# A change to a kernel

A Trainium2 kernel in raw Bass. Each change is traced through the code before it is run; then its result is given, and at the end why.

## The inputs

From the reference program:

~~~python
kernel_name = 'mk_audio_tower_d1_tok_audfeat768_r4_5dee88'
~~~

The reference program's inputs, by name, type and shape:

~~~text
x: float32 [64, 90, 250]
L0_tok_W: float32 [192, 1440]
L0_tok_b: float32 [192]
L0_attn_W_qkv: float32 [192, 576]
L0_attn_b_qkv: float32 [576]
L0_ffn_norm_scale: float32 [192]
L0_ffn_gate_w: float32 [16, 192]
L0_ffn_gate_b: float32 [16]
L0_ffn_mlp1_w: float32 [16, 768, 192]
L0_ffn_mlp1_b: float32 [16, 768]
L0_ffn_mlp2_w: float32 [16, 192, 384]
L0_ffn_mlp2_b: float32 [16, 192]
~~~

## The kernel

This version passes the check below. Parts that the changes do not touch are left out, as marked.

~~~python
from contextlib import ExitStack
import concourse.bass as bass
from concourse import mybir
F32 = mybir.dt.float32
F16 = mybir.dt.float16
I32 = mybir.dt.int32
U32 = mybir.dt.uint32
ALU = mybir.AluOpType
ACT = mybir.ActivationFunctionType
AX = mybir.AxisListType
CLIPS, CHANNELS, PATCH, SEQ = 64, 90, 16, 15
TOKENS = CLIPS * SEQ
# ... lines 13 to 20 stand in the diff
E, K, I = 16, 4, 384
IC = I // 128
SLOTS = 128
SLOT_BITS = 7
MT = TOKENS * K // SLOTS + E - 1
PAIRS = TILES * K
AHEAD = 2
EPS = 1e-5
# ... lines 29 to 44 stand in the diff
            return ctx.enter_context(nc.sbuf_tensor(name, shape, dt))
# ... lines 46 to 55 stand in the diff
        b2_sb = sb("b2_sb", [E, H])
        tokb_sb = sb("tokb_sb", [TT, H])
        vb_sb = sb("vb_sb", [TT, H])
        qkb_sb = sb("qkb_sb", [HK, 4])
        nscale_sb = sb("nscale_sb", [TT, H])
        gateb_sb = sb("gateb_sb", [TT, E])
        ident = sb("ident", [128, 128])
        clip_mask = sb("clip_mask", [TT, TT])
        before = sb("before", [TT, SLOTS], F16)
        ones = sb("ones", [TT, SLOTS], F16)
# ... lines 66 to 77 stand in the diff
        ln2_all = sb("ln2_all", [128, TILES * H])
        ln2 = ln2_all[0:TT, :].rearrange("p (i n) -> p i n", i=TILES)
        bn = sb("bn", [TT, TILES, 6])
        mv = sb("mv", [TT, TILES, 2])
        mv2 = sb("mv2", [TT, TILES, 2])
        var_eps = sb("var_eps", [TT, TILES])
        rstd = sb("rstd", [TT, TILES])
        var2 = sb("var2", [TT, TILES, 2])
        rstd2 = sb("rstd2", [TT, TILES, 2])
# ... lines 87 to 93 left out
        fold_1 = sb("fold_1", [TT, 1])
        int_sb = key_all[:, 0:3 * 160].bitcast(I32).rearrange("p (a n) -> p a n", a=3)
# ... lines 96 to 106 left out
        nh = TILES * K * E
# ... lines 108 to 113 left out
        ev = sb("ev", [TT, TILES, K])
        es = sb("es", [TT, TILES])
        route = sb("route", [TT, TILES, K])
        comb = sb("comb", [TT, TILES, E])
        comb_prod = qkvw[0:TT, 0:K * TILES * E].rearrange("p (k i e) -> p k i e", k=K, i=TILES)
        combT = sb("combT", [E, TILES, TT])
        cnt_i = tokw[0:E, 2 * nh:2 * nh + 2 * TT].bitcast(I32).rearrange("p (a t) -> p a t", a=2)
# ... lines 121 to 124 left out
        ended = sb("ended", [E, MT], F16)
        o = K * TILES * E
# ... lines 127 to 149 stand in the diff
        o = HC * (H + 1)
        ps_fold = bank[3][0:HK, 0:o].rearrange("p (c n) -> p c n", c=HC)
# ... lines 152 to 158 left out
        late = [bank[int(i < TILES - 1)] for i in range(TILES)]
        ps_tT = [late[i][0:HK, 0:HC * TT].rearrange("p (c t) -> p c t", c=HC) for i in range(TILES)]
# ... lines 161 to 182 stand in the diff
        s_const = sem("s_const")
        s_iotas = sem("s_iotas")
        s_emb = sem("s_emb")
        s_h = sem("s_h")
        s_stat = sem("s_stat")
# ... lines 188 to 202 left out
        s_pT = sem("s_pT")
        s_pTc = sem("s_pTc")
# ... lines 205 to 211 stand in the diff
        s_t = sem("s_t")
        s_trow = sem("s_trow")
# ... lines 214 to 226 left out
        s_route = sem("s_route")
        s_comb = sem("s_comb")
        s_cT = sem("s_cT")
        s_cTc = sem("s_cTc")
# ... lines 231 to 236 stand in the diff
        s_own = sem("s_own")
        s_owner = sem("s_owner")
# ... lines 239 to 241 left out
        s_hot = sem("s_hot")
        s_hot_pool = sem("s_hot_pool")
# ... lines 244 to 320 stand in the diff
            def link(ins):
                nonlocal n
                n += 1
# ... lines 324 to 331 stand in the diff
            link(g.memset(clip_mask[:, :], 0.0))
            cm = clip_mask[:, :].rearrange("p (b w) -> p b w", w=SEQ)
            link(g.affine_select(out=cm, in_=cm, compare_op=ALU.is_ge, fill=OFF_CLIP, base=0,
                                 pattern=[[-SEQ, TT // SEQ], [0, SEQ]], channel_multiplier=1))
            g.affine_select(out=cm, in_=cm, compare_op=ALU.is_ge, fill=OFF_CLIP, base=SEQ - 1,
                            pattern=[[SEQ, TT // SEQ], [0, SEQ]], channel_multiplier=-1).then_inc(s_const, 1)
            g.memset(ones[:, :], 1.0).then_inc(s_const, 1)
            link(g.memset(before[:, :], 1.0))
            g.affine_select(out=before[:, :], in_=before[:, :], compare_op=ALU.is_ge, fill=0.0, base=-1,
                            pattern=[[1, SLOTS]], channel_multiplier=-1).then_inc(s_const, 1)
            link(g.memset(lower[:, :, :], float(SLOTS)))
            g.affine_select(out=lower[:, :, :], in_=lower[:, :, :], compare_op=ALU.is_ge, fill=0.0, base=-1,
                            pattern=[[0, TILES], [1, E]], channel_multiplier=-1).then_inc(s_const, 1)
            link(g.memset(upto[:, :], 1.0))
# ... lines 346 to 378 stand in the diff
                    root2(i - 2)
                if i + AHEAD < TILES:
# ... lines 381 to 387 left out
            pool.wait_ge(s_route, 1)
# ... lines 389 to 393 left out
            g.tensor_tensor(comb[:, :, :], comb_prod[:, 0], comb_prod[:, 1], ALU.add).then_inc(s_comb, 1)
            pool.wait_ge(s_pos, 1)
# ... lines 396 to 433 stand in the diff
                    act.wait_ge(s_v, i - 1)
                    act.wait_ge(s_s, i - 1)
                a.copy(hT[:, i % 2], ps_hT).then_inc(s_hTc, 1)
# ... lines 437 to 472 left out
                    copy_hT(i + 1)
            act.wait_ge(s_dv, 1)
# ... lines 475 to 521 stand in the diff
            n = 0
            def link(ins):
                nonlocal n
# ... lines 525 to 544 stand in the diff
                                ALU.subtract, ALU.mult).then_inc(s_hn, 1)
            def scores(i):
# ... lines 547 to 550 left out
                d.scalar_tensor_tensor(out=sm[:, :], in0=ps_s, scalar=v[:, i % 2, H:H + 1], in1=clip_mask[:, :],
                                       op0=ALU.add, op1=ALU.add).then_inc(s_sm, 1)
# ... lines 553 to 574 left out
            def residual_and_pick(i, j):
# ... lines 576 to 578 left out
                d.scalar_tensor_tensor(out=h[:, i, :], in0=ps_o, scalar=rsum[:, i:i + 1], in1=h[:, i, :],
                                       op0=ALU.mult, op1=ALU.add).then_inc(s_h2, 1)
# ... lines 581 to 583 left out
                d.bn_stats(bn[:, i, :], h[:, i, :]).then_inc(s_bn, 1)
# ... lines 585 to 587 left out
                d.bn_aggr(mv2[:, i, :], bn[:, i, :]).then_inc(s_stat2, 1)
# ... lines 589 to 594 stand in the diff
                d.scalar_tensor_tensor(out=uc[:, i % 2, :], in0=h[:, i, :], scalar=mv2[:, i, 0:1],
                                       in1=nscale_sb[:, :], op0=ALU.subtract, op1=ALU.mult).then_inc(s_u, 1)
            def normalise2(i):
                dve.wait_ge(s_rms, i + 1)
                dve.wait_ge(s_u, i + 1)
                d.tensor_scalar(hn[:, i, :], uc[:, i % 2, :], rstd2[:, i, 1:2], None, ALU.mult).then_inc(s_t, 1)
# ... lines 601 to 646 left out
            hots(EARLY, TILES)
# ... lines 648 to 659 stand in the diff
            with nc.allow_low_precision("whole numbers"):
                link(d.tensor_reduce(pos_i[:, 0, :], prod3, AX.X, ALU.add))
# ... lines 662 to 664 left out
            link(d.tensor_copy(pos_hi, pos_i[:, 2, :]))
# ... lines 666 to 671 stand in the diff
            for c in [c for c in range(PAIRS) if c % POOL_EVERY < POOL_EVERY - 1]:
# ... lines 673 to 705 stand in the diff
            def turn_h(i):
# ... lines 707 to 709 left out
                for c in range(HC):
                    ins = t.transpose(ps_hT[:, c, :], hn[:, i, c * HK:(c + 1) * HK], ident[0:TT, 0:TT])
# ... lines 712 to 726 stand in the diff
                        ins = t.matmul(dst, lhs(c), rhs(c), start=(c == 0), stop=(c == HC - 1))
                    return ins
# ... lines 729 to 733 left out
                product(ps_fold_1, lambda c: qkb_sb[:, c:c + 1].to_broadcast([HK, TT]),
                        lambda c: qkb_sb[:, HC + c:HC + c + 1]).then_inc(s_fold, 1)
# ... lines 736 to 781 left out
            def gate(i):
# ... lines 783 to 786 left out
                ins.then_inc(s_gate, 1)
            def count(lo, hi):
                for i in range(lo, hi):
                    ins = t.matmul(ps_cnt, mask[:, i, :], ones[:, 0:TT], start=(i == 0), stop=(i == TILES - 1))
                return ins
            for i in range(AHEAD):
                embed(i)
# ... lines 794 to 800 stand in the diff
                    score(i - 1)
                if i + AHEAD < TILES:
# ... lines 803 to 835 left out
            for n in range(2):
                for i in range(4):
                    ins = t.transpose(ps_cT[n][:, i, :], comb[:, 4 * n + i, :], ident[0:TT, 0:TT])
                ins.then_inc(s_cT, 1)
            def bias2(q):
                pe.wait_ge(s_cTc, q // 2 + 1)
                for i in range(2):
                    ins = t.matmul(ps_b2[q][:, i, :], combT[:, 2 * q + i, :], b2_sb[:, :],
                                   start=True, stop=True)
# ... lines 845 to 851 stand in the diff
                    pe.wait_ge(s_hot, c + K - by_pool)
                    pe.wait_ge(s_hot_pool, by_pool)
                    pe.wait_ge(s_hi_val, c // K + 1)
                ins = t.matmul(ps_rows, lo_hot[:, c, :], hi_val[:, c, :, :],
                               start=(c == 0), stop=(c == PAIRS - 1))
            ins.then_inc(s_rows, 1)
# ... lines 858 to 930 stand in the diff
                                 w[:, 2 * H:].reshape(HC, HK, H)], axis=2).transpose(1, 0, 2),
        "qk_b": a["L0_attn_b_qkv"][:2 * H].reshape(4, HK).transpose(1, 0),
        "v_b": a["L0_attn_b_qkv"][2 * H:].reshape(1, H),
# ... lines 934 to 949 stand in the diff
~~~

## The check

Each version is built for the chip and then run in the instruction-level simulator with its race detector on. The run must end, and the outputs must be finite and agree with the reference within bounds. A version can fail by a data race, a semaphore race, a deadlock, NaN or inf, wrong values, a read of memory that it has not written, or a refusal by the build. The simulator fills memory that was never written with NaN and refuses most reads of bytes that still belong to an earlier tile.

## Change 1, to the kernel above

~~~diff
--- before.py
+++ after.py
@@ -13,8 +13,10 @@
 TILES = 8
 TT = TOKENS // TILES
 FEAT = CHANNELS * PATCH
-FC = 12
-FK = FEAT // FC
+FK = 128
+FC = FEAT // FK
+FR = FEAT - FC * FK
+STRIPS = FK // FR
 H = 192
 HC = 2
 HK = H // HC
@@ -29,16 +31,23 @@
 LIMIT, ALPHA = 7.0, 1.702
 SCALE = 1.0 / float(H) ** 0.5
 OFF_CLIP = -1.0e30
-ROW = H + E
-W1E = HC * 2 * I
-W2E = IC * H
-RING = 3
-UNROLL = 2 * RING
+KA = 128
+KB = H - KA
+ROW = H + KB + E
+BIAS = 2 * I + I
+STAGE = BIAS + 2 * IC
+WE = STAGE + IC * H
+RING = 5
 FIRST = (0, 2, 6, FC)
 EARLY = TILES - 2
+XG = 6
+YS = 6
+GETS = 5
+STAGES = 3
+SKIP = 4096.0
 POOL_EVERY = 3
-def audio_tower_kernel(nc, x, tok_w, tok_b, qkv_w, qk_b, v_b, norm_scale, gate_w, gate_b,
-                       w1, b1, w2, b2, out):
+def audio_tower_kernel(nc, x, x_rem, tok_w, tok_w_rem, tok_b, qkv_w, qk_b, v_b, norm_scale, gate_w, gate_b,
+                       w12, b2, out):
     ctx = ExitStack()
     with ctx:
         def sb(name, shape, dt=F32):
@@ -46,10 +55,10 @@
         def sem(name):
             return ctx.enter_context(nc.semaphore(name))
         t_rows = nc.dram_tensor("t_rows", (TOKENS, ROW), F32).ap()
-        w1_sb = sb("w1_sb", [128, E * W1E])
-        w2_sb = sb("w2_sb", [128, E * W2E])
-        tokw = sb("tokw", [128, FC * H])
-        tokw_sb = tokw[0:FK, :].rearrange("p (c n) -> p c n", c=FC)
+        w_sb = sb("w_sb", [128, E * WE])
+        tokw = sb("tokw", [128, (FC + STRIPS) * H])
+        tokw_sb = tokw[:, 0:FC * H].rearrange("p (c n) -> p c n", c=FC)
+        tokw_rem = tokw[:, FC * H:(FC + STRIPS) * H].rearrange("p (c n) -> p c n", c=STRIPS)
         qkvw = sb("qkvw", [128, HC * (3 * H + 2)])
         qkvw_sb = qkvw[0:HK, :].rearrange("p (c n) -> p c n", c=HC)
         gatew_sb = sb("gatew_sb", [HK, HC, E])
@@ -66,12 +75,13 @@
         iota_e = sb("iota_e", [TT, E])
         iota_s = sb("iota_s", [TT, SLOTS], F16)
         token_id = sb("token_id", [TT, TILES])
-        pad_row = sb("pad_row", [SLOTS, 2])
         lower = sb("lower", [E, TILES, E], F16)
-        eps_sb = sb("eps_sb", [TT, 1])
-        minus_half = sb("minus_half", [TT, 1])
+        minus_half = sb("minus_half", [TT, 2])
+        var_mult = sb("var_mult", [TT, 2])
+        var_add = sb("var_add", [TT, 2])
         uc = sb("uc", [TT, 2, H])
         x_sb = sb("x_sb", [FK, RING * FC * TT])
+        xrem_sb = sb("xrem_sb", [FK, TILES // STRIPS, TT])
         h = sb("h", [TT, TILES, H])
         hn_all = sb("hn_all", [128, TILES * H])
         hn = hn_all[0:TT, :].rearrange("p (i n) -> p i n", i=TILES)
@@ -127,23 +137,30 @@
         pos_i = qkvw[0:TT, o:o + 3 * PAIRS].bitcast(I32).rearrange("p (a c) -> p a c", a=3)
         pos_lo = qkvw[0:TT, o + 3 * PAIRS:o + 4 * PAIRS]
         pos_hi = qkvw[0:TT, o + 4 * PAIRS:o + 5 * PAIRS].bitcast(F16)[:, 0:PAIRS]
-        owner = sb("owner", [1, MT], I32)
+        owner = sb("owner", [1, 2 * MT + 6], I32)
+        counts = sb("counts", [E, 2], F16)
         pad_now = sb("pad_now", [SLOTS, MT])
         get_row = sb("get_row", [SLOTS, MT], U32)
         put_row = sb("put_row", [SLOTS, MT], U32)
-        xg = [hn_all[:, c * ROW:(c + 1) * ROW] for c in range(RING)]
-        ysb = [hn_all[:, RING * ROW + c * H:RING * ROW + (c + 1) * H] for c in range(RING)]
-        weight = sb("weight", [SLOTS, RING])
-        xT = sb("xT", [HK + 1, 2, HC, SLOTS])
-        glu, lin, sig, gs = (ln2_all[:, n * I:(n + 1) * I] for n in range(4))
-        act_a = tokw[:, 2 * nh:2 * nh + I]
-        aT = tokw[:, 2 * nh + I:2 * nh + 2 * I].rearrange("p (c t) -> p c t", c=IC)
+        xg_all = sb("xg_all", [SLOTS, XG * ROW])
+        xg = [xg_all[:, c * ROW:(c + 1) * ROW] for c in range(XG)]
+        ysb = [ln2_all[:, c * H:(c + 1) * H] for c in range(YS)]
         x_ring = x_sb[:, :].rearrange("p (r c t) -> p r c t", r=RING, c=FC)
-        half = x_sb[:, :].bitcast(F16)
         nl = PAIRS * SLOTS
         nr = PAIRS * MT
-        lo_hot = half[:, 0:nl].rearrange("p (c s) -> p c s", c=PAIRS)
-        hi_val = half[:, nl:nl + 2 * nr].rearrange("p (c v m) -> p c v m", c=PAIRS, v=2)
+        o = STAGES * STAGE
+        stage = [x_sb[:, c * STAGE:(c + 1) * STAGE] for c in range(STAGES)]
+        lo = x_sb[:, o:o + nl // 2]
+        lo_hot = x_sb[0:TT, o:o + nl // 2].bitcast(F16).rearrange("p (c s) -> p c s", c=PAIRS)
+        glu = [lo[:, c * I:(c + 1) * I] for c in (0, 1)]
+        gs = [lo[:, (2 + c) * I:(3 + c) * I] for c in (0, 1)]
+        lin = lo[:, 4 * I:5 * I]
+        o += nl // 2
+        xT = [x_sb[:, o + c * 2 * SLOTS:o + (c + 1) * 2 * SLOTS].rearrange("p (c t) -> p c t", c=2) for c in (0, 1)]
+        o = 2 * nh + 2 * TT
+        hi = tokw[:, o:o + nr]
+        hi_val = tokw[0:TT, o:o + nr].bitcast(F16).rearrange("p (c v m) -> p c v m", c=PAIRS, v=2)
+        act_a = [hi[:, c * I:(c + 1) * I] for c in (0, 1)]
         bank = [ctx.enter_context(nc.psum_tensor(f"bank{n}", [128, 512], F32)) for n in range(8)]
         ps_emb = [bank[int(i == 1)][0:TT, 0:H] for i in range(TILES)]
         ps_hT = bank[2][0:HK, 0:HC * TT].rearrange("p (c t) -> p c t", c=HC)
@@ -161,22 +178,24 @@
         ps_gate = [late[i][0:TT, HC * TT:HC * TT + E] for i in range(TILES)]
         ps_end = bank[7][0:E, 0:1]
         ps_owner = bank[7][0:1, 1:1 + MT]
+        ps_first = bank[7][0:1, 1 + MT:1 + 2 * MT]
         ps_rank = bank[4][0:TT, 0:TILES * E]
         ps_cnt = bank[5][0:E, 0:TT]
         ps_rows = bank[6][0:SLOTS, 0:2 * MT]
         ps_cT = [bank[n][0:E, 0:4 * TT].rearrange("p (c t) -> p c t", c=4) for n in (0, 1)]
         ps_b2 = [bank[n][0:TT, 0:2 * H].rearrange("p (c t) -> p c t", c=2) for n in (3, 2, 4, 5)]
-        ps_glu = bank[0][:, 0:I]
-        ps_lin = bank[1][:, 0:I]
-        ps_aT = bank[2][:, 0:IC * SLOTS].rearrange("p (c t) -> p c t", c=IC)
-        ps_xT = bank[3][0:HK, 0:HC * SLOTS].rearrange("p (c t) -> p c t", c=HC)
-        ps_y = bank[4][:, 0:H]
-        s_x = [sem(f"s_x{c}") for c in range(RING)]
+        ps_glu = [bank[n][:, 0:I] for n in (0, 1)]
+        ps_lin = [bank[n][:, 0:I] for n in (7, 2)]
+        ps_xT = bank[6][:, 0:2 * SLOTS].rearrange("p (c t) -> p c t", c=2)
+        ps_y = [bank[n][:, 0:H] for n in (3, 4)]
+        s_x = [sem(f"s_x{c}") for c in range(TILES)]
+        s_xrem = sem("s_xrem")
+        s_wrem = sem("s_wrem")
         s_first = [sem(f"s_first{n}") for n in range(len(FIRST) - 1)]
         s_small = sem("s_small")
         s_qkvw = sem("s_qkvw")
-        s_w1 = sem("s_w1")
-        s_w2 = sem("s_w2")
+        s_w = sem("s_w")
+        s_wone = sem("s_wone")
         N_SMALL = 6
         s_tokb = sem("s_tokb")
         s_pool = sem("s_pool")
@@ -205,7 +224,7 @@
         s_o = sem("s_o")
         s_h2 = sem("s_h2")
         s_stat2 = sem("s_stat2")
-        s_rstd2 = sem("s_rstd2")
+        s_var2 = sem("s_var2")
         s_rms = sem("s_rms")
         s_vb = sem("s_vb")
         s_u = sem("s_u")
@@ -231,6 +250,7 @@
         s_b2 = sem("s_b2")
         s_b2c = sem("s_b2c")
         s_cntc = sem("s_cntc")
+        s_one = sem("s_one")
         s_cnt = sem("s_cnt")
         s_end = sem("s_end")
         s_ended = sem("s_ended")
@@ -244,77 +264,61 @@
         s_rows = sem("s_rows")
         s_table = sem("s_table")
         s_base = sem("s_base")
-        s_got = [sem(f"s_got{c}") for c in range(RING)]
-        s_put = sem("s_put")
+        s_got = [sem(f"s_got{c}") for c in range(XG)]
+        s_put = [sem(f"s_put{c}") for c in range(YS)]
         s_base_out = sem("s_base_out")
-        s_weight = sem("s_weight")
+        s_landed = sem("s_landed")
         s_xT = sem("s_xT")
         s_xTc = sem("s_xTc")
+        s_stage = sem("s_stage")
+        s_up = sem("s_up")
         s_glu = sem("s_glu")
-        s_gluc = sem("s_gluc")
-        s_sig = sem("s_sig")
+        s_silu = sem("s_silu")
         s_lin = sem("s_lin")
-        s_linc = sem("s_linc")
-        s_gs = sem("s_gs")
         s_a = sem("s_a")
-        s_aT = sem("s_aT")
-        s_aTc = sem("s_aTc")
         s_y = sem("s_y")
         s_yc = sem("s_yc")
-        def wait(eng, s, value):
-            if not isinstance(value, int) or value > 0:
-                eng.wait_ge(s, value)
-        def slot_steps(eng, step):
-            whole = (MT - 2) // UNROLL
-            for c in range(UNROLL + 1):
-                step(0, c)
-            with eng.Fori(1, whole) as g:
-                for c in range(1, UNROLL + 1):
-                    step(g, c)
-            for c in range(1, MT - UNROLL * whole):
-                step(whole, c)
+        EXPERTS_EACH = 4
+        def expert_numbers(engine, j):
+            n = min(EXPERTS_EACH, MT - j)
+            return nc.values_load_multi_w_load_instructions(owner[0:1, j:j + n], engines=[engine],
+                                                            min_val=0, max_val=E - 1)[1]
         block = ctx.enter_context(nc.Block())
         @block.sync
         def _(sp):
             for n in range(len(FIRST) - 1):
                 c = slice(FIRST[n], FIRST[n + 1])
-                sp.dma_start(tokw_sb[:, c, :], tok_w[:, c, :]).then_inc(s_first[n], 16)
                 sp.dma_start(x_ring[:, 0, c], x[0][:, c, :]).then_inc(s_first[n], 16)
-            def load_expert(e):
-                sp.dma_start(w1_sb[0:HK, e * W1E:(e + 1) * W1E], w1[e]).then_inc(s_w1, 16)
-                sp.dma_start(w2_sb[:, e * W2E:(e + 1) * W2E], w2[e]).then_inc(s_w2, 16)
-            for i in range(1, TILES):
+            sp.dma_start(xrem_sb[:, :, :], x_rem).then_inc(s_xrem, 16)
+            def load_tile(i):
                 if i >= RING:
                     sp.wait_ge(s_emb, i - RING + 1)
-                sp.dma_start(x_ring[:, i % RING], x[i]).then_inc(s_x[i % RING], 16)
-                if i == 1:
-                    sp.dma_start(tokb_sb[:, :], tok_b.broadcast_to([TT, H])).then_inc(s_tokb, 16)
-                if i == RING - 1:
-                    sp.dma_start(vb_sb[:, :], v_b.broadcast_to([TT, H])).then_inc(s_small, 16)
-                    sp.dma_start(nscale_sb[:, :], norm_scale.broadcast_to([TT, H])).then_inc(s_small, 16)
-                    sp.dma_start(gateb_sb[:, :], gate_b.broadcast_to([TT, E])).then_inc(s_small, 16)
-                    sp.dma_start(qkb_sb[:, :], qk_b).then_inc(s_small, 16)
-                    sp.dma_start(gatew_sb[:, :, :], gate_w).then_inc(s_small, 16)
-                    sp.dma_start(b2_sb[:, :], b2).then_inc(s_small, 16)
-                    sp.dma_start(qkvw_sb[:, :, 0:3 * H + 1], qkv_w).then_inc(s_qkvw, 16)
-                    sp.dma_start(w1_sb[HK:HK + 1, :].rearrange("p (e c n) -> p e c n", e=E, c=HC)[:, :, HC - 1, :],
-                                 b1).then_inc(s_w1, 16)
-                if i >= RING:
-                    for e in range(2 * (i - RING), 2 * (i - RING) + 2):
-                        load_expert(e)
+                sp.dma_start(x_ring[:, i % RING], x[i]).then_inc(s_x[i], 16)
+            def load_expert(e):
+                sp.dma_start(w_sb[:, e * WE:(e + 1) * WE], w12[e]).then_inc(s_w, 16)
+            for i in range(1, RING):
+                load_tile(i)
+            for i in range(RING, TILES):
+                for e in range(2 * (i - RING), 2 * (i - RING) + 2):
+                    load_expert(e)
+                load_tile(i)
             for e in range(2 * (TILES - RING), E):
                 load_expert(e)
             for i in range(TILES):
                 sp.wait_ge(s_t, i + 1)
-                sp.dma_start(t_rows[i * TT:(i + 1) * TT, 0:H], hn[:, i, :]).then_inc(s_trow, 16)
-            sp.wait_ge(s_w2, 16 * E)
-            sp.dma_start(out[TOKENS:TOKENS + SLOTS, :], w2_sb[:, 0:H]).then_inc(s_base_out, 16)
+                rows = t_rows[i * TT:(i + 1) * TT, :]
+                sp.dma_start(rows[:, 0:H], hn[:, i, :]).then_inc(s_trow, 16)
+                sp.dma_start(rows[:, H:H + KB], hn[:, i, KA:H]).then_inc(s_trow, 16)
             sp.wait_ge(s_comb, 1)
-            sp.dma_start(t_rows.rearrange("(i p) n -> p i n", p=TT)[:, :, H:ROW], comb[:, :, :]).then_inc(s_trow, 16)
+            sp.dma_start(t_rows.rearrange("(i p) n -> p i n", p=TT)[:, :, H + KB:ROW],
+                         comb[:, :, :]).then_inc(s_trow, 16)
             sp.wait_ge(s_b2c, 4)
-            sp.dma_start(out[0:TOKENS, :].rearrange("(i p) n -> p i n", p=TT), h[:, :, :]).then_inc(s_base_out, 16)
-            sp.wait_ge(s_base_out, 32)
-            sp.wait_ge(s_put, 16 * MT)
+            sp.dma_start(out.rearrange("(i p) n -> p i n", p=TT), h[:, :, :]).then_inc(s_base_out, 16)
+            sp.wait_ge(s_base_out, 16)
+            sp.sem_inc(s_landed, 1)
+            for j in range(MT):
+                sp.wait_ge(s_put[j % YS], 16 * (j // YS + 1))
+                sp.sem_inc(s_landed, 1)
         @block.gpsimd
         def _(pool):
             n = 0
@@ -324,8 +328,11 @@
                 ins.then_inc(s_pool, 1)
                 pool.wait_ge(s_pool, n)
             g = nc.gpsimd
-            link(g.memset(eps_sb[:, :], EPS))
-            link(g.memset(minus_half[:, :], -0.5))
+            g.memset(minus_half[:, :], -0.5)
+            g.memset(var_mult[:, 0:1], 1.0)
+            g.memset(var_mult[:, 1:2], 1.0 + EPS)
+            g.memset(var_add[:, 0:1], EPS)
+            link(g.memset(var_add[:, 1:2], EPS * EPS))
             link(g.memset(ident[:, :], 0.0))
             g.affine_select(out=ident[:, :], in_=ident[:, :], compare_op=ALU.not_equal, fill=1.0, base=0,
                             pattern=[[-1, 128]], channel_multiplier=1).then_inc(s_const, 1)
@@ -346,33 +353,27 @@
             g.affine_select(out=upto[:, :], in_=upto[:, :], compare_op=ALU.is_ge, fill=0.0, base=0,
                             pattern=[[1, E]], channel_multiplier=-1).then_inc(s_const, 1)
             pool.wait_ge(s_const, 6)
-            g.memset(xT[HK:HK + 1, :, :, :], 1.0).then_inc(s_const, 1)
-            pool.wait_ge(s_const, 7)
             g.iota(int_sb[:, 0, :], pattern=[[1, 160]], base=0, channel_multiplier=0).then_inc(s_iotas, 1)
             g.iota(int_sb[:, 1, 0:TILES], pattern=[[TT, TILES]], base=0, channel_multiplier=1).then_inc(s_iotas, 1)
-            g.iota(int_sb[:, 2, 0:1], pattern=[[1, 1]], base=TOKENS, channel_multiplier=1).then_inc(s_iotas, 1)
             def root(i):
                 pool.wait_ge(s_stat, i + 1)
-                link(g.tensor_tensor(var_eps[:, i:i + 1], mv[:, i, 1:2], eps_sb[:, :], ALU.add))
                 g.tensor_tensor(rstd[:, i:i + 1], var_eps[:, i:i + 1], minus_half[:, 0:1], ALU.pow).then_inc(s_rstd, 1)
             def v_bias(i):
                 pool.wait_ge(s_hn, i + 1)
                 g.tensor_tensor(h[:, i, :], h[:, i, :], vb_sb[:, :], ALU.add).then_inc(s_vb, 1)
             def root2(i):
-                pool.wait_ge(s_stat2, i + 1)
-                link(g.tensor_scalar(var2[:, i, 1:2], mv2[:, i, 1:2], 1.0 + EPS, EPS * EPS, ALU.mult, ALU.add))
-                g.tensor_tensor(rstd2[:, i, 1:2], var2[:, i, 1:2], minus_half[:, 0:1], ALU.pow).then_inc(s_rms, 1)
-                link(g.tensor_tensor(var2[:, i, 0:1], mv2[:, i, 1:2], eps_sb[:, :], ALU.add))
-                g.tensor_tensor(rstd2[:, i, 0:1], var2[:, i, 0:1], minus_half[:, 0:1], ALU.pow).then_inc(s_rstd2, 1)
+                pool.wait_ge(s_var2, i + 1)
+                g.tensor_tensor(rstd2[:, i, :], var2[:, i, :], minus_half[:, :], ALU.pow).then_inc(s_rms, 1)
             def add_norm2(i):
-                pool.wait_ge(s_rstd2, i + 1)
+                pool.wait_ge(s_rms, i + 1)
                 link(g.tensor_scalar(ln2[:, i, :], h[:, i, :], mv2[:, i, 0:1], rstd2[:, i, 0:1],
                                      ALU.subtract, ALU.mult))
                 pool.wait_ge(s_u, i + 1)
                 g.tensor_tensor(h[:, i, :], h[:, i, :], ln2[:, i, :], ALU.add).then_inc(s_base, 1)
+            for i in range(AHEAD):
+                root(i)
             pool.wait_ge(s_small, 16 * N_SMALL)
             for i in range(AHEAD):
-                root(i)
                 v_bias(i)
             for i in range(TILES + 2):
                 if i >= 2:
@@ -396,38 +397,51 @@
             for c in range(POOL_EVERY - 1, PAIRS, POOL_EVERY):
                 g.tensor_scalar(lo_hot[:, c, :], iota_s[:, :], pos_lo[:, c:c + 1], None,
                                 ALU.is_equal).then_inc(s_hot_pool, 1)
-            def gather(m, slot):
-                g.indirect_dma_start(out=xg[slot], out_offset=None, in_=t_rows,
+            def gather(m):
+                g.indirect_dma_start(out=xg[m % XG], out_offset=None, in_=t_rows,
                                      in_offset=bass.IndirectOffsetOnAxis(ap=get_row[:, m:m + 1], axis=0),
-                                     ).then_inc(s_got[slot], 16)
-            def scatter(m, slot):
-                if m > 0:
-                    pool.wait_ge(s_put, 16 * m)
+                                     ).then_inc(s_got[m % XG], 16)
+            def scatter(m):
+                after = pool.value_load(owner[0:1, MT + m:MT + m + 1], min_val=1, max_val=MT + 1)
+                pool.wait_ge(s_yc, m + 1)
+                pool.wait_ge(s_landed, after)
                 g.indirect_dma_start(out=out,
                                      out_offset=bass.IndirectOffsetOnAxis(ap=put_row[:, m:m + 1], axis=0),
-                                     in_=ysb[slot], in_offset=None, compute_op=ALU.add,
-                                     ).then_inc(s_put, 16)
+                                     in_=ysb[m % YS], in_offset=None, compute_op=ALU.add,
+                                     bounds_check=TOKENS - 1, oob_is_err=False,
+                                     ).then_inc(s_put[m % YS], 16)
             pool.wait_ge(s_table, 1)
-            pool.wait_ge(s_trow, 16 * (TILES + 1))
-            for m in range(2):
-                gather(m, m)
+            pool.wait_ge(s_trow, 16 * (2 * TILES + 1))
+            for m in range(GETS):
+                gather(m)
+            pool.wait_ge(s_table, 2)
+            pool.wait_ge(s_owner, 2)
             for j in range(MT):
-                if j + 2 < MT:
+                if j + GETS < MT:
                     if j > 0:
                         pool.wait_ge(s_xT, j)
-                        pool.wait_ge(s_weight, j)
-                    gather(j + 2, (j + 2) % RING)
+                        pool.wait_ge(s_yc, j)
+                    gather(j + GETS)
                 if j > 0:
-                    if j == 1:
-                        pool.wait_ge(s_table, 2)
-                        pool.wait_ge(s_base_out, 32)
-                    pool.wait_ge(s_yc, j)
-                    scatter(j - 1, (j - 1) % RING)
-            pool.wait_ge(s_yc, MT)
-            scatter(MT - 1, (MT - 1) % RING)
+                    scatter(j - 1)
+            scatter(MT - 1)
         @block.scalar
         def _(act):
             a = nc.scalar
+            for n in range(len(FIRST) - 1):
+                c = slice(FIRST[n], FIRST[n + 1])
+                act.dma_start(tokw_sb[:, c, :], tok_w[:, c, :]).then_inc(s_first[n], 16)
+            act.dma_start(tokb_sb[:, :], tok_b.broadcast_to([TT, H])).then_inc(s_tokb, 16)
+            act.wait_ge(s_one, 1)
+            for n in range(STRIPS):
+                act.dma_start(tokw_rem[n * FR:(n + 1) * FR, n, :], tok_w_rem).then_inc(s_wrem, 16)
+            act.dma_start(qkvw_sb[:, :, 0:3 * H + 1], qkv_w).then_inc(s_qkvw, 16)
+            act.dma_start(qkb_sb[:, :], qk_b).then_inc(s_small, 16)
+            act.dma_start(vb_sb[:, :], v_b.broadcast_to([TT, H])).then_inc(s_small, 16)
+            act.dma_start(nscale_sb[:, :], norm_scale.broadcast_to([TT, H])).then_inc(s_small, 16)
+            act.dma_start(gateb_sb[:, :], gate_b.broadcast_to([TT, E])).then_inc(s_small, 16)
+            act.dma_start(gatew_sb[:, :, :], gate_w).then_inc(s_small, 16)
+            act.dma_start(b2_sb[:, :], b2).then_inc(s_small, 16)
             def copy_hT(i):
                 act.wait_ge(s_hT, i + 1)
                 if i >= 2:
@@ -475,47 +489,43 @@
             a.activation(ev[:, :, :], dv[:, :, :], ACT.Exp).then_inc(s_ev, 1)
             for n in range(2):
                 act.wait_ge(s_cT, n + 1)
-                a.copy(combT[:, 4 * n:4 * n + 4, :], ps_cT[n]).then_inc(s_cTc, 1)
+                a.activation(combT[:, 4 * n:4 * n + 4, :], ps_cT[n], ACT.Copy, scale=ALPHA).then_inc(s_cTc, 1)
             act.wait_ge(s_hi, 1)
             for i in range(TILES):
                 c = slice(K * i, K * i + K)
                 a.activation(hi_val[:, c, 0, :], hi_val[:, c, 1, :], ACT.Copy,
                              scale=token_id[:, i:i + 1]).then_inc(s_hi_val, 1)
-            a.activation(sig[:, 0:1], pad_row[:, 0:1], ACT.Sigmoid)
-            act.wait_ge(s_owner, 1)
-            def copy_xT(j, slot, buf):
-                act.wait_ge(s_xT, j + 1)
-                wait(act, s_lin, j - 1)
-                a.copy(xT[0:HK, buf], ps_xT).then_inc(s_xTc, 1)
-                e = act.value_load(owner[0:1, bass.ds(j, 1) if not isinstance(j, int) else slice(j, j + 1)],
-                                   min_val=0, max_val=E - 1)
-                wait(act, s_yc, j + 1 - RING)
-                a.copy(weight[:, slot:slot + 1], xg[slot][:, bass.ds(e + H, 1)]).then_inc(s_weight, 1)
-            def copy_aT(j):
-                act.wait_ge(s_aT, j + 1)
-                wait(act, s_y, j)
-                a.copy(aT[:, :, :], ps_aT).then_inc(s_aTc, 1)
-            def copy_y(j, slot):
+            a.activation(fold_1[:, :], fold_1[:, :], ACT.Silu)
+            act.wait_ge(s_owner, 2)
+            act.wait_ge(s_wone, 1)
+            number = {}
+            def stage_up(j):
+                if j % EXPERTS_EACH == 0:
+                    for n, e in enumerate(expert_numbers(a.engine, j)):
+                        number[j + n] = e
+                if j >= STAGES:
+                    act.wait_ge(s_up, IC * (j - STAGES + 1))
+                a.copy(stage[j % STAGES], w_sb[:, bass.ds(number[j] * WE, STAGE)]).then_inc(s_stage, 1)
+            def silu(j):
+                act.wait_ge(s_glu, j + 1)
+                if j >= 2:
+                    act.wait_ge(s_a, j - 1)
+                a.activation(gs[j % 2], glu[j % 2], ACT.Silu, scale=ALPHA).then_inc(s_silu, 1)
+            def copy_y(j):
                 act.wait_ge(s_y, j + 1)
-                wait(act, s_put, 16 * (j + 1 - RING))
-                act.wait_ge(s_weight, j + 1)
-                a.activation(ysb[slot], ps_y, ACT.Copy, scale=weight[:, slot:slot + 1]).then_inc(s_yc, 1)
-            copy_xT(0, 0, 0)
-            def step(gi, c):
-                j = UNROLL * gi + c
-                first = isinstance(j, int) and j == 0
-                if not first:
-                    copy_aT(j - 1)
-                act.wait_ge(s_gluc, j + 1)
-                wait(act, s_gs, j)
-                a.activation(sig, glu, ACT.Sigmoid, scale=ALPHA).then_inc(s_sig, 1)
-                if not (isinstance(j, int) and j == MT - 1):
-                    copy_xT(j + 1, (c + 1) % RING, (c + 1) % 2)
-                if not first:
-                    copy_y(j - 1, (c - 1) % RING)
-            slot_steps(act, step)
-            copy_aT(MT - 1)
-            copy_y(MT - 1, (MT - 1) % RING)
+                if j >= YS:
+                    act.wait_ge(s_landed, j - YS + 2)
+                a.activation(ysb[j % YS], ps_y[j % 2], ACT.Copy,
+                             scale=xg[j % XG][:, bass.ds(number[j] + H + KB, 1)]).then_inc(s_yc, 1)
+            for j in range(STAGES - 1):
+                stage_up(j)
+            for j in range(MT):
+                if j + STAGES - 1 < MT:
+                    stage_up(j + STAGES - 1)
+                silu(j)
+                if j > 0:
+                    copy_y(j - 1)
+            copy_y(MT - 1)
         @block.vector
         def _(dve):
             d = nc.vector
@@ -525,20 +535,21 @@
                 n += 1
                 ins.then_inc(s_dve, 1)
                 dve.wait_ge(s_dve, n)
-            dve.wait_ge(s_iotas, 3)
+            d.memset(tokw_rem[:, :, :], 0.0).then_inc(s_one, 1)
+            d.memset(counts[:, 0:1], 1.0)
+            dve.wait_ge(s_iotas, 2)
             d.tensor_copy(iota_e[:, :], int_sb[0:TT, 0, 0:E])
             d.tensor_copy(iota_s[:, :], int_sb[0:TT, 0, 0:SLOTS])
             d.tensor_copy(token_id[:, :], int_sb[0:TT, 1, 0:TILES])
             d.tensor_copy(iota_c[:, :], int_sb[0:E, 0, 0:MT])
-            link(d.tensor_copy(pad_row[:, 0:1], int_sb[:, 2, 0:1]))
-            d.tensor_scalar(pad_row[:, 1:2], pad_row[:, 0:1], -1.0, None, ALU.mult)
             dve.wait_ge(s_tokb, 16)
             def embed(i):
                 dve.wait_ge(s_emb, i + 1)
                 d.tensor_tensor(h[:, i, :], ps_emb[i], tokb_sb[:, :], ALU.add).then_inc(s_h, 1)
                 dve.wait_ge(s_h, i + 1)
                 link(d.bn_stats(bn[:, i, :], h[:, i, :]))
-                d.bn_aggr(mv[:, i, :], bn[:, i, :]).then_inc(s_stat, 1)
+                link(d.bn_aggr(mv[:, i, :], bn[:, i, :]))
+                d.tensor_scalar(var_eps[:, i:i + 1], mv[:, i, 1:2], EPS, None, ALU.add).then_inc(s_stat, 1)
             def normalise(i):
                 dve.wait_ge(s_rstd, i + 1)
                 d.tensor_scalar(hn[:, i, :], h[:, i, :], mv[:, i, 0:1], rstd[:, i:i + 1],
@@ -589,6 +600,8 @@
                 if j >= 0:
                     their_experts(j)
                 dve.wait_ge(s_stat2, i + 1)
+                d.scalar_tensor_tensor(out=var2[:, i, :], in0=var_mult[:, :], scalar=mv2[:, i, 1:2], in1=var_add[:, :],
+                                       op0=ALU.mult, op1=ALU.add).then_inc(s_var2, 1)
                 if i >= 2:
                     dve.wait_ge(s_t, i - 1)
                     dve.wait_ge(s_tT, i - 1)
@@ -648,12 +661,14 @@
             dve.wait_ge(s_ev, 1)
             link(d.tensor_reduce(es[:, :], ev[:, :, :], AX.X, ALU.add))
             link(d.reciprocal(es[:, :], es[:, :]))
-            d.tensor_tensor(route[:, :, :], ev[:, :, :], es[:, :].unsqueeze(2).to_broadcast([TT, TILES, K]),
-                            ALU.mult).then_inc(s_route, 1)
+            d.scalar_tensor_tensor(out=route[:, :, :], in0=ev[:, :, :], scalar=1.0 / ALPHA,
+                                   in1=es[:, :].unsqueeze(2).to_broadcast([TT, TILES, K]),
+                                   op0=ALU.mult, op1=ALU.mult).then_inc(s_route, 1)
             dve.wait_ge(s_cnt, 1)
             link(d.tensor_scalar(cnt_i[:, 0, :], ps_cnt, float(SLOTS - 1), None, ALU.add))
             link(d.tensor_scalar(cnt_i[:, 1, :], cnt_i[:, 0, :], SLOT_BITS, None, ALU.arith_shift_right))
             d.tensor_copy(cnt_t[:, :], cnt_i[:, 1, :]).then_inc(s_cntc, 1)
+            d.tensor_copy(counts[:, 1:2], cnt_i[:, 1, 0:1])
             dve.wait_ge(s_rank, 1)
             link(d.tensor_tensor(prod, hot, ps_rank.rearrange("p (i e) -> p i e", e=E).unsqueeze(2)
                                  .to_broadcast([TT, TILES, K, E]), ALU.mult))
@@ -666,6 +681,9 @@
             d.tensor_tensor(hi_val[:, :, 1, :], pos_hi.unsqueeze(2).to_broadcast([TT, PAIRS, MT]),
                             iota_s[:, 0:MT].unsqueeze(1).to_broadcast([TT, PAIRS, MT]),
                             ALU.is_equal).then_inc(s_hi, 1)
+            dve.wait_ge(s_w, 16 * E)
+            lin_bias = w_sb[:, :].rearrange("p (e n) -> p e n", e=E)[:, :, BIAS + IC:STAGE]
+            d.tensor_scalar(lin_bias, lin_bias, 1.0, None, ALU.add).then_inc(s_wone, 1)
             dve.wait_ge(s_end, 1)
             link(d.tensor_copy(cnt_c[:, :], ps_end))
             d.tensor_scalar(ended[:, :], iota_c[:, :], cnt_c[:, 0:1], None, ALU.is_ge).then_inc(s_ended, 1)
@@ -673,33 +691,49 @@
                 d.tensor_scalar(lo_hot[:, c, :], iota_s[:, :], pos_lo[:, c:c + 1], None,
                                 ALU.is_equal).then_inc(s_hot, 1)
             dve.wait_ge(s_own, 1)
-            d.tensor_scalar(owner[:, :], ps_owner, float(E - 1), None, ALU.min).then_inc(s_owner, 1)
+            d.tensor_scalar(owner[:, 0:MT], ps_owner, float(E - 1), None, ALU.min).then_inc(s_owner, 1)
+            d.tensor_scalar(owner[:, MT:2 * MT], ps_first, 1.0, None, ALU.add).then_inc(s_owner, 1)
             dve.wait_ge(s_rows, 1)
             d.tensor_copy(get_row[:, :], ps_rows[:, 0:MT]).then_inc(s_table, 1)
-            link(d.tensor_scalar(pad_now[:, :], ps_rows[:, MT:2 * MT], pad_row[:, 1:2], pad_row[:, 0:1],
-                                 ALU.mult, ALU.add))
+            link(d.tensor_scalar(pad_now[:, :], ps_rows[:, MT:2 * MT], -SKIP, SKIP, ALU.mult, ALU.add))
             d.tensor_tensor(put_row[:, :], pad_now[:, :], ps_rows[:, 0:MT], ALU.add).then_inc(s_table, 1)
             dve.wait_ge(s_base, TILES)
             for q in range(4):
                 dve.wait_ge(s_b2, q + 1)
                 d.tensor_tensor(h[:, 2 * q:2 * q + 2, :], h[:, 2 * q:2 * q + 2, :], ps_b2[q],
                                 ALU.add).then_inc(s_b2c, 1)
-            def step(gi, c):
-                j = UNROLL * gi + c
-                dve.wait_ge(s_glu, j + 1)
-                wait(dve, s_gs, j)
-                d.tensor_scalar(glu, ps_glu, LIMIT, None, ALU.min).then_inc(s_gluc, 1)
-                dve.wait_ge(s_sig, j + 1)
-                wait(dve, s_a, j)
-                d.tensor_tensor(gs, glu, sig, ALU.mult).then_inc(s_gs, 1)
+            def copy_xT(j):
+                dve.wait_ge(s_xT, j + 1)
+                d.tensor_copy(xT[j % 2], ps_xT).then_inc(s_xTc, 1)
+            def clip(j):
+                bias = stage[j % STAGES][:, BIAS:STAGE]
+                for m in range(IC):
+                    c = slice(m * SLOTS, (m + 1) * SLOTS)
+                    dve.wait_ge(s_up, IC * j + m + 1)
+                    ins = d.tensor_scalar(glu[j % 2][:, c], ps_glu[j % 2][:, c], bias[:, m:m + 1], LIMIT,
+                                          ALU.add, ALU.min)
+                ins.then_inc(s_glu, 1)
+                if j > 0:
+                    dve.wait_ge(s_a, j)
+                for m in range(IC):
+                    c = slice(m * SLOTS, (m + 1) * SLOTS)
+                    ins = d.tensor_scalar(lin[:, c], ps_lin[j % 2][:, c], bias[:, IC + m:IC + m + 1], LIMIT + 1.0,
+                                          ALU.add, ALU.min)
+                ins.then_inc(s_lin, 1)
+            def gated(j):
+                dve.wait_ge(s_silu, j + 1)
                 dve.wait_ge(s_lin, j + 1)
-                d.tensor_scalar(lin, ps_lin, LIMIT, -LIMIT, ALU.min, ALU.max).then_inc(s_linc, 1)
-                dve.wait_ge(s_linc, j + 1)
-                dve.wait_ge(s_gs, j + 1)
-                wait(dve, s_aT, j)
-                d.scalar_tensor_tensor(out=act_a, in0=lin, scalar=1.0, in1=gs,
-                                       op0=ALU.add, op1=ALU.mult).then_inc(s_a, 1)
-            slot_steps(dve, step)
+                if j >= 2:
+                    dve.wait_ge(s_y, j - 1)
+                d.scalar_tensor_tensor(out=act_a[j % 2], in0=lin, scalar=1.0 - LIMIT, in1=gs[j % 2],
+                                       op0=ALU.max, op1=ALU.mult).then_inc(s_a, 1)
+            copy_xT(0)
+            copy_xT(1)
+            for j in range(MT):
+                clip(j)
+                if j + 2 < MT:
+                    copy_xT(j + 2)
+                gated(j)
         @block.tensor
         def _(pe):
             t = nc.tensor
@@ -712,15 +746,18 @@
                 ins.then_inc(s_hT, 1)
             def embed(i):
                 if i >= 1:
-                    pe.wait_ge(s_x[i % RING], 16 * (i // RING + (i % RING > 0)))
+                    pe.wait_ge(s_x[i], 16)
                 if i >= 2:
                     pe.wait_ge(s_h, i if i > 2 else 1)
                 for c in range(FC):
                     if i == 0 and c in FIRST:
                         pe.wait_ge(s_first[FIRST.index(c)], 32)
-                    ins = t.matmul(ps_emb[i], x_ring[:, i % RING, c, :], tokw_sb[:, c, :],
-                                   start=(c == 0), stop=(c == FC - 1))
-                ins.then_inc(s_emb, 1)
+                    t.matmul(ps_emb[i], x_ring[:, i % RING, c, :], tokw_sb[:, c, :], start=(c == 0), stop=False)
+                if i == 0:
+                    pe.wait_ge(s_xrem, 16)
+                    pe.wait_ge(s_wrem, 16 * STRIPS)
+                t.matmul(ps_emb[i], xrem_sb[:, i % (TILES // STRIPS), :], tokw_rem[:, i // (TILES // STRIPS), :],
+                         start=False, stop=True).then_inc(s_emb, 1)
             def fold_weights():
                 def product(dst, lhs, rhs):
                     for c in range(HC):
@@ -794,7 +831,7 @@
             pe.wait_ge(s_small, 16 * N_SMALL)
             pe.wait_ge(s_qkvw, 16)
             fold_weights()
-            pe.wait_ge(s_const, 7)
+            pe.wait_ge(s_const, 6)
             turn_h(0)
             for i in range(TILES + 2):
                 if 1 <= i <= TILES:
@@ -845,7 +882,8 @@
                 ins.then_inc(s_b2, 1)
             bias2(0)
             pe.wait_ge(s_ended, 1)
-            t.matmul(ps_owner, ones[0:E, 0:1], ended[:, :], start=True, stop=True).then_inc(s_own, 1)
+            t.matmul(ps_owner, counts[:, 0:1], ended[:, :], start=True, stop=True)
+            t.matmul(ps_first, counts[:, 1:2], ended[:, :], start=True, stop=True).then_inc(s_own, 1)
             for c in range(PAIRS):
                 if c % K == 0:
                     by_pool = (c + K) // POOL_EVERY
@@ -858,73 +896,79 @@
             pe.wait_ge(s_pos, 1)
             for q in range(1, 4):
                 bias2(q)
-            pe.wait_ge(s_w1, 16 * (E + 1))
-            pe.wait_ge(s_w2, 16 * E)
-            def turn_x(slot, uses):
-                pe.wait_ge(s_got[slot], 16 * uses)
-                for c in range(HC):
-                    ins = t.transpose(ps_xT[:, c, :], xg[slot][:, c * HK:(c + 1) * HK], ident[:, :])
+            def turn_x(j):
+                pe.wait_ge(s_got[j % XG], 16 * (j // XG + 1))
+                if j == 0:
+                    pe.wait_ge(s_table, 2)
+                else:
+                    pe.wait_ge(s_xTc, j)
+                for c in range(2):
+                    ins = t.transpose(ps_xT[:, c, :], xg[j % XG][:, c * KA:(c + 1) * KA], ident[:, :])
                 ins.then_inc(s_xT, 1)
-            def expert(j):
-                return pe.value_load(owner[0:1, bass.ds(j, 1) if not isinstance(j, int) else slice(j, j + 1)],
-                                     min_val=0, max_val=E - 1)
-            def up(e, part, dst, buf):
-                for c in range(HC):
-                    rows = HK + (c == HC - 1)
-                    ins = t.matmul(dst, xT[0:rows, buf, c, :],
-                                   w1_sb[0:rows, bass.ds(e * W1E + (2 * c + part) * I, I)],
-                                   start=(c == 0), stop=(c == HC - 1))
-                return ins
-            def turn_a(j):
+            def up(j):
+                pe.wait_ge(s_stage, j + 1)
+                pe.wait_ge(s_xTc, j + 1)
+                if j < 2:
+                    pe.wait_ge(s_b2c, 2)
+                w = stage[j % STAGES]
+                x_t = xT[j % 2]
+                outs = (ps_glu[j % 2], ps_lin[j % 2])
+                for p in range(2):
+                    for m in range(IC):
+                        t.matmul(outs[p][:, m * SLOTS:(m + 1) * SLOTS], w[:, p * I + m * 128:p * I + (m + 1) * 128],
+                                 x_t[:, 0, :], start=(m == 0), stop=False, skip_group_check=True)
+                for m in range(IC):
+                    for p in range(2):
+                        r = slice(p * KB, (p + 1) * KB)
+                        ins = t.matmul(outs[p][:, m * SLOTS:(m + 1) * SLOTS],
+                                       w[r, 2 * I + m * 128:2 * I + (m + 1) * 128], x_t[r, 1, :],
+                                       start=False, stop=True, skip_group_check=True)
+                    ins.then_inc(s_up, 1)
+            number = {}
+            def down(j):
+                if j % EXPERTS_EACH == 0:
+                    for n, e in enumerate(expert_numbers(t.engine, j)):
+                        number[j + n] = e
                 pe.wait_ge(s_a, j + 1)
-                wait(pe, s_aTc, j)
+                if j >= 2:
+                    pe.wait_ge(s_yc, j - 1)
+                else:
+                    pe.wait_ge(s_b2c, 3)
                 for c in range(IC):
-                    ins = t.transpose(ps_aT[:, c, :], act_a[:, c * 128:(c + 1) * 128], ident[:, :])
-                ins.then_inc(s_aT, 1)
-            def down(e, j):
-                pe.wait_ge(s_aTc, j + 1)
-                wait(pe, s_yc, j)
-                for c in range(IC):
-                    ins = t.matmul(ps_y, aT[:, c, :], w2_sb[:, bass.ds(e * W2E + c * H, H)],
+                    ins = t.matmul(ps_y[j % 2], act_a[j % 2][:, c * SLOTS:(c + 1) * SLOTS],
+                                   w_sb[:, bass.ds(number[j] * WE + STAGE + c * H, H)],
                                    start=(c == 0), stop=(c == IC - 1))
                 ins.then_inc(s_y, 1)
-            def step(gi, c):
-                j = UNROLL * gi + c
-                first = isinstance(j, int) and j == 0
-                last = isinstance(j, int) and j == MT - 1
-                e = expert(j)
-                pe.wait_ge(s_xTc, j + 1)
-                wait(pe, s_gluc, j)
-                up(e, 0, ps_glu, c % 2).then_inc(s_glu, 1)
-                if not first:
-                    if isinstance(j, int) and j == 1:
-                        pe.wait_ge(s_b2c, 4)
-                    turn_a(j - 1)
-                if not last:
-                    turn_x((c + 1) % RING, UNROLL // RING * gi + (c + 1) // RING + 1)
-                wait(pe, s_linc, j)
-                up(e, 1, ps_lin, c % 2).then_inc(s_lin, 1)
-                if not first:
-                    down(expert(j - 1), j - 1)
-            pe.wait_ge(s_b2c, 1)
-            turn_x(0, 1)
-            slot_steps(pe, step)
-            turn_a(MT - 1)
-            down(expert(MT - 1), MT - 1)
+            turn_x(0)
+            pe.wait_ge(s_owner, 2)
+            for j in range(MT):
+                if j + 1 < MT:
+                    turn_x(j + 1)
+                up(j)
+                if j > 0:
+                    down(j - 1)
+            down(MT - 1)
 def kernel(**inputs):
     import numpy as np
     import concourse.bacc as bacc
     from concourse.bass_utils import run_bass_kernel_spmd
     a = {k: np.asarray(v) for k, v in inputs.items()}
     x = a["x"][:, :, :SEQ * PATCH].reshape(TILES, CLIPS // TILES, CHANNELS, SEQ, PATCH)
-    x = x.transpose(0, 2, 4, 1, 3).reshape(TILES, FC, FK, TT).transpose(0, 2, 1, 3)
-    w1 = a["L0_ffn_mlp1_w"].reshape(E, I, 2, HC, HK).transpose(0, 4, 3, 2, 1).reshape(E, HK, W1E)
-    b1 = a["L0_ffn_mlp1_b"].reshape(E, I, 2).transpose(0, 2, 1).reshape(1, E, 2 * I)
-    w2 = a["L0_ffn_mlp2_w"].reshape(E, H, IC, 128).transpose(0, 3, 2, 1).reshape(E, 128, W2E)
+    x = x.transpose(0, 2, 4, 1, 3).reshape(TILES, FEAT, TT)
+    x_rem = x[:, FC * FK:].reshape(STRIPS, TILES // STRIPS, FR, TT).transpose(0, 2, 1, 3)
+    x = x[:, :FC * FK].reshape(TILES, FC, FK, TT).transpose(0, 2, 1, 3)
+    tok_w = a["L0_tok_W"].transpose(1, 0)
+    w1 = a["L0_ffn_mlp1_w"].reshape(E, I, 2, H).transpose(0, 3, 2, 1)
+    b1 = a["L0_ffn_mlp1_b"].reshape(E, IC, 128, 2).transpose(0, 2, 3, 1).reshape(E, 128, 2 * IC)
+    w2 = a["L0_ffn_mlp2_w"].reshape(E, H, IC, 128).transpose(0, 3, 2, 1).reshape(E, 128, IC * H)
+    w12 = np.concatenate([w1[:, :KA].reshape(E, KA, 2 * I),
+                          w1[:, KA:].transpose(0, 2, 1, 3).reshape(E, 2 * KB, I), b1, w2], axis=2)
     w = a["L0_attn_W_qkv"]
     arrays = {
         "x": x,
-        "tok_w": a["L0_tok_W"].reshape(H, FC, FK).transpose(2, 1, 0),
+        "x_rem": x_rem.reshape(FK, TILES // STRIPS, TT),
+        "tok_w": tok_w[:FC * FK].reshape(FC, FK, H).transpose(1, 0, 2),
+        "tok_w_rem": tok_w[FC * FK:],
         "tok_b": a["L0_tok_b"].reshape(1, H),
         "qkv_w": np.concatenate([w[:, 0:H].T.reshape(HC, HK, H), w[:, H:2 * H].T.reshape(HC, HK, H),
                                  a["L0_attn_b_qkv"][H:2 * H].reshape(HC, HK, 1),
@@ -934,16 +978,14 @@
         "norm_scale": a["L0_ffn_norm_scale"].reshape(1, H),
         "gate_w": a["L0_ffn_gate_w"].reshape(E, HC, HK).transpose(2, 1, 0),
         "gate_b": a["L0_ffn_gate_b"].reshape(1, E),
-        "w1": w1,
-        "b1": b1,
-        "w2": w2,
+        "w12": w12,
         "b2": a["L0_ffn_mlp2_b"],
     }
     arrays = {f"in_{k}": np.ascontiguousarray(v) for k, v in arrays.items()}
     nc = bacc.Bacc("TRN2", target_bir_lowering=False, num_devices=1)
     args = [nc.dram_tensor(k, v.shape, mybir.dt.from_np(v.dtype), kind="ExternalInput").ap()
             for k, v in arrays.items()]
-    out = nc.dram_tensor("out", (TOKENS + SLOTS, H), F32, kind="ExternalOutput").ap()
+    out = nc.dram_tensor("out", (TOKENS, H), F32, kind="ExternalOutput").ap()
     audio_tower_kernel(nc, *args, out)
     r = run_bass_kernel_spmd(nc, [arrays], core_ids=[0])
-    return r.results[0]["out"][:TOKENS].reshape(CLIPS, SEQ, H)
+    return r.results[0]["out"].reshape(CLIPS, SEQ, H)
~~~

### Trace

1. Hunks in the diff's order.
   - Constants: FK=128, FC=11, FR=32, STRIPS=4. KA=128, KB=64, ROW=272, BIAS=1152, STAGE=1158, WE=1734. RING=5, XG=YS=6, GETS=5, STAGES=3. MT=960*4/128+15=45, PAIRS=32.
   - Buffers: `w_sb` replaces two weight buffers. `tokw`, `x_sb` and `owner` grow. `xrem_sb`, `counts`, `var_mult`, `var_add` and `xg_all` are new. `stage`, `lo`, `xT` and `hi` are carved from `x_sb` and `tokw`.
   - PSUM: `ps_glu` in banks 0,1; `ps_lin` in 7,2; `ps_xT` in 6; `ps_y` in 3,4; `ps_first` in 7.
   - Semaphores: `s_x` per tile, and new `s_wone`, `s_landed`, `s_stage`, `s_up` and `s_silu`, with per-slot `s_put`.
   - Queues: weight loads partly move to ACT. The variance epsilon moves to DVE and scatters get a bounds check. The expert loop is unrolled, with the hidden layer produced already transposed.
   - Host: new layouts for `x_rem`, `tok_w_rem` and `w12`; `out` loses its pad rows.

2. Space and carving. `w_sb` is 16*1734*4=110976 B against 135168 B before. `x_sb` grows by 9120 B, `tokw` by 2304, `xg_all` adds 6528, `xrem_sb` 960, and `xT` releases 2048. The total shrinks. Inside `x_sb`: 3474+2048+512=6034 of 6600 floats. `lo` needs 5*384=1920 of 2048. `hi` spans 1264..2704 of 2880. Every carving fits.

3. Does the remainder embedding read unwritten bytes? DVE zeroes `tokw_rem` and signals `s_one`. ACT waits for it, then loads four 32-row strips, and PE waits for `s_wrem` at 64. Tile i=5 uses `xrem_sb[:, 1]` and strip 2. The host layout puts tile 5 at rows 64..95, column block 1, which matches. `s_first` receives 16 from SP and 16 from ACT, so 32 is right.

4. Does the x ring overwrite a tile in use? Tile 5 takes slot 0 after `s_emb>=1`, and tile 7 takes slot 2 after 3. The increment sits on the remainder matmul, and matmuls complete in order. That is safe.

5. Arithmetic. `gs` becomes ALPHA*g*sigmoid(ALPHA*g). `route` carries 1/ALPHA, and `combT` is scaled back by ALPHA for b2. The linear half is min(x+b+1, 8), then max with -6, which equals clamp(x,-7,7)+1. Weight rows 64..127 of the second block hold the linear half's last 64 features. `xT` rows 64..127 hold the duplicate columns from `rows[:, H:H+KB]`. The values agree.

6. Accumulation bits in `up`. The m=0 matmul has `start=True` and clears the bank. m=1,2 find clear bits and overwrite, and the second pass adds. Row halves 0..63 write only the glu bank and 64..127 only the lin bank, so different row halves do not share a bank.

7. May DVE read `ps_glu` when it does? The second pass issues for m=0 one glu and one lin matmul, and the latter does `ins.then_inc(s_up, 1)`. PE then goes directly to m=1, writing `outs[0][:, 128:256]` in the same bank, with no wait between. DVE in `clip(0)` waits `dve.wait_ge(s_up, IC * j + m + 1)`, that is 1, and reads `ps_glu[0][:, 0:128]` in bank 0. So with `s_up`=1, DVE reads bank 0 on all four quadrants while PE may write columns 128:256 of bank 0 on all four. The Trainium skill's PSUM page says disjoint columns of one bank × quadrant still collide between TensorE and VectorE, and that guarding must be by bank, not address. Nothing orders DVE's read at m=0 against PE's writes at m=1 and m=2. At j=1 it is bank 1, at j=44 bank 0 again. This is a bank conflict on every expert step. The first `ps_lin` read comes after DVE has waited for m=2, so that half is ordered.

8. Is `stage` reused too early? DVE reads `bias` from `stage[j % STAGES]` in the glu part and, after `then_inc(s_glu, 1)`, again in the lin part through `bias[:, IC + m:...]`. ACT at loop trip 1 runs `stage_up(3)`, which overwrites all 1158 columns of `stage[0]`, bias columns 1155..1157 included. Its guard is `act.wait_ge(s_up, 3)`, meaning only that PE finished `up(0)`. ACT's earlier `silu(0)` waited `s_glu>=1`, which covers the glu reads of `clip(0)` and not its lin reads.
   Could another edge cover them? `copy_y(0)` comes after `stage_up(3)`. At trip 10, `stage_up(12)` rewrites slot 0, used by step 9. Preceding waits are `silu(9)` (`s_glu>=10`) and `copy_y(8)`, which leads through `s_y` to `gated(8)`, which precedes `clip(9)`. The lin reads of `clip(9)` remain unordered. This is a second write-after-read race.

9. Other PSUM reuse. `up(j)` waits `s_xTc>=j+1`, and `copy_xT(j)` follows `clip(j-2)` on DVE, so the bank of j-2 is free. Bank 2 is released by `s_b2c>=2`, banks 3 and 4 by `s_b2c>=3`, bank 6 by `s_table>=2`, and bank 7 by `s_owner>=2`. All are guarded.

10. Gathers: `gather(j+5)` at j=1 takes slot 0 after `s_xT>=1` and `s_yc>=1`, the last readers of slot 0. Scatter m waits for `s_landed` at first+1, at most m+1, so no cycle arises, and tiles of one expert touch distinct tokens. `ysb` reuse at j=6 waits for `s_landed>=2`, which is the base store plus scatter 0. These hold. Deadlock is not indicated anywhere in the printed waits.

11. Weighing: values, space and progress look sound. The faults are step 7, where PE and DVE share one bank from the first expert step, and step 8, where ACT overwrites bias columns that DVE may still read. Both are unordered accesses in the same letter. Step 7 is met first. The forecast is a data race report, with some room for a checker that judges by address and by the actual timing.

Verdict before the run: it fails with a data race (chance of passing: 21 in 100).

### Result

The version failed with a data race.

~~~text
PsumBankConflict: PSUM bank conflict (core 0): DVE READ(bank0) and the earlier PE WRITE(bank0) both use PSUM bank 0, partitions 0-31, and nothing orders them: the earlier instruction is PE instruction #317 and engine DVE is only synchronized with PE instructions through #314.
Prior Instruction I-4308 :  PE Matmult out=[dt.float32@bank0_set+256:[[512, 128], [1, 128]]] in=[dt.float32@x_sb_set+5650:[[6600, 64], [1, 128]], dt.float32@x_sb_set+1024:[[6600, 64], [1, 128]]] start_tensor_calc=False stop_tensor_calc=True tile_size=(64, 128) tile_position=(0, 0) 
Current Instruction I-3100 : DVE TensorScalarPtr wait:S[s_up]>=1 out=[dt.float32@x_sb_set+3474:[[6600, 128], [1, 128]]] in=[dt.float32@bank0_set:[[512, 128], [1, 128]], dt.float32@x_sb_set+1152:[[6600, 128], [1, 1]], 7] op0=AluOpType.add reverse0=False op1=AluOpType.min reverse1=False apply_transpose=False is_tensor_scalar_addr=False is_scalar_tensor_tensor=False is_tensor_tensor_scan=False negate_second_output=False 
~~~

## Trying a fix

Step 7: DVE's `s_up>=1` read of bank 0 meets PE #317's write at column 256; DVE is ordered only through #314. Clip must await all three increments, keeping bank alternation. Step 8's sibling also needs mending: `stage_up` must await `s_lin` before replacing the bias.

~~~diff
--- before.py
+++ after.py
@@ -506,4 +506,5 @@
                 if j >= STAGES:
                     act.wait_ge(s_up, IC * (j - STAGES + 1))
+                    act.wait_ge(s_lin, j - STAGES + 1)
                 a.copy(stage[j % STAGES], w_sb[:, bass.ds(number[j] * WE, STAGE)]).then_inc(s_stage, 1)
             def silu(j):
@@ -708,7 +709,7 @@
             def clip(j):
                 bias = stage[j % STAGES][:, BIAS:STAGE]
+                dve.wait_ge(s_up, IC * (j + 1))
                 for m in range(IC):
                     c = slice(m * SLOTS, (m + 1) * SLOTS)
-                    dve.wait_ge(s_up, IC * j + m + 1)
                     ins = d.tensor_scalar(glu[j % 2][:, c], ps_glu[j % 2][:, c], bias[:, m:m + 1], LIMIT,
                                           ALU.add, ALU.min)
~~~

At `s_up>=3*(j+1)` every matmul of `up(j)` is complete, and `up(j+2)` waits through `s_xTc` for the clips of j. `stage_up(j+2)` now waits for `clip(j-1)`, whose `silu(j-2)` ACT has already issued, so no cycle arises. No space changes. The remaining risk is a later fault hidden by the early stop, above all in the overlapping scatters. Chance of passing: 82 in 100.

The patched version passed the check.

The pass confirms that waiting for the whole of `up(j)` cures the bank conflict; the patched version was not run on a chip. The `s_lin` hunk closes step 8's gap but was not tested alone, and makes the retained `s_up` wait redundant. The patch gives up clipping a gate slice while PE still works on later ones. Another place, not tried, is `up`: finish the gate half first and signal it.

## Why change 1 failed

By the message and the Trainium skill's PSUM page, two engines on one bank × quadrant collide even at disjoint columns. Before the change, `s_glu` was signalled only after a whole `up(e, 0, ps_glu, c % 2)`, so DVE read a finished bank. A chip would be exposed too: by that page, overlapping accesses raise `PSUM_COLLISION` and can return wrong data. Whether they overlap in time on a chip was not run.

The trace in hindsight. Step 7 decided it, and the message names its pair of engines and its bank. Step 5 has a slip of notation: the clipped linear half equals clamp(x+b,-7,7)+1, with the bias inside the clamp.

Step 8's second race is real in the printed code: the `s_up` wait does not cover the linear-half bias reads. The message does not report it, and the patched version adds the wait that does. The result closes the doubt in step 11 about a checker that judges by address. The failing run did not settle step 5's arithmetic, but the patched version leaves those operations unchanged and agrees with the reference.

To carry over. When a change signals a consumer after each column slice of a matmul group, check whether the producer still writes other slices of the same PSUM bank in the same 32-partition quadrant. Also check that a buffer's reuse wait covers every reader, including late bias reads on another engine.
